# A change to a kernel

A Trainium2 kernel in raw Bass. Each change is traced through the code before it is run; then its result is given, and at the end why.

## The inputs

From the reference program:

~~~python
kernel_name = 'mk_gnn_ffn_d2_gnn_r16_1f936d'
~~~

The reference program's inputs, by name, type and shape:

~~~text
x: float32 [625, 512]
src: int32 [20000]
dst: int32 [20000]
L0_gnn_W_conv: float32 [512, 128]
L0_gnn_b_conv: float32 [128]
L0_gnn_W_lin: float32 [128, 512]
L0_gnn_b_lin: float32 [512]
L0_ffn_Wa: float32 [3, 160, 160]
L0_ffn_ba: float32 [3, 160]
L0_ffn_Ws: float32 [3, 160, 160]
L0_ffn_bs: float32 [3, 160]
L1_gnn_W: float32 [3, 512, 512]
L1_gnn_b: float32 [3, 512]
L1_ffn_Wr: float32 [15, 512]
L1_ffn_br: float32 [15]
L1_ffn_W1: float32 [16, 512, 2048]
L1_ffn_b1: float32 [16, 2048]
L1_ffn_W2: float32 [16, 2048, 512]
L1_ffn_b2: float32 [16, 512]
~~~

## The kernel

This version passes the check below. Parts that the changes do not touch are left out, as marked.

~~~python
from contextlib import ExitStack
import numpy as np
import concourse.bass as bass
from concourse import mybir
F32 = mybir.dt.float32
BF16 = mybir.dt.bfloat16
F16 = mybir.dt.float16
I32 = mybir.dt.int32
U32 = mybir.dt.uint32
ALU = mybir.AluOpType
ACT = mybir.ActivationFunctionType
AX = mybir.AxisListType
N_NODES, DIM, N_EDGES = 625, 512, 20000
NCH = 5
NC = N_NODES // NCH
KD = DIM // 128
HALF = (N_NODES + 1) // 2
NPAD = 2 * HALF
HALVES = ((0, HALF), (HALF, N_NODES))
EPS = 1e-5
RING = 4
GROUP = RING * NC
EG = N_EDGES // GROUP
DW = NC + 1
ACT_D = 2
GE = 160
GM, GT = 128, GE - 128
CASES = 4
NT = CASES + 1
NF = 5
RESULT = 100
NE, HID = 16, 2048
MH = HID // 128
SA, SB_ = 64, 32
SLOTS = SA + SB_
MORE = (N_NODES - 1) // SLOTS
MAX_PAIRS = NE // 2 + -(-MORE // 2)
TAB = 2 * MAX_PAIRS
ROUND = 12582912.0
def build(nc, x, src, dst, Wconv, bconv, Wlin, blin, Wa, ba, Ws, bs, Wg, bg, Wr, br, W1, b1, W2, b2, out):
    ctx = ExitStack()
    with ctx:
        ctx.enter_context(nc.allow_non_contiguous_dma(reason="small bias columns"))
        def sb(name, shape, dt=F32):
            return ctx.enter_context(nc.sbuf_tensor(name, shape, dt))
        def sem(name):
            return ctx.enter_context(nc.semaphore(name))
        w1_sb = [sb(f"w1_{b}", [128, KD, HID]) for b in range(2)]
        w2_sb = [sb(f"w2_{b}", [128, MH, DIM]) for b in range(2)]
        xs = sb("xs", [128, NCH, DIM])
        xn = sb("xn", [128, NCH, DIM])
        XT = sb("XT", [128, 4 * NPAD])
        H = sb("H", [128, NCH * DIM])
        FB = sb("FB", [128, 4 * NPAD])
        C = sb("C", [128, NCH, NPAD])
        G = sb("G", [128, KD * DIM])
# ... lines 57 to 62 left out
        iota = sb("iota", [128, NPAD], F16)
        rev = sb("rev", [128, NCH, 64], F16)
        stats = sb("stats", [128, NCH, 6])
        mv = sb("mv", [128, NCH, 2])
        rstd = sb("rstd", [128, NCH])
# ... lines 68 to 77 left out
        gidx = sb("gidx", [128, NCH], U32)
# ... lines 79 to 84 left out
        P = ctx.enter_context(nc.psum_tensor("P", [128, 8, 512], F32))
        sqd = H[:, 1504:1504 + (ACT_D * DW + 1) // 2].bitcast(BF16)[:, 0:ACT_D * DW].rearrange("p (r n) -> p r n", r=ACT_D)
        assert RING * HALF + RING * DW // 2 <= 1504
        S = H[:, 0:RING * HALF].bitcast(BF16).rearrange("p (r n) -> p r n", r=RING)
        D = H[:, RING * HALF:RING * HALF + RING * DW // 2].bitcast(BF16).rearrange("p (r n) -> p r n", r=RING)
# ... lines 90 to 111 left out
        def ffn_features(layer, t):
            if t < CASES:
                return (FB if layer else XT)[:, t * N_NODES:(t + 1) * N_NODES]
            return H[:, layer * N_NODES:(layer + 1) * N_NODES]
        def ffn_group(g):
            layer, h, t = g // (2 * NT), g // NT % 2, g % NT
            return (layer, t) + HALVES[h]
        bg2_b = FB[:, 0:DIM]
        wr_nat = XT[0:15, 1280:1280 + DIM]
        h_sb = H[:, 0:3 * DIM].rearrange("p (t n) -> p t n", t=3)
        xT = [H[:, 1536 + b * KD * SLOTS:1536 + (b + 1) * KD * SLOTS].rearrange("p (k s) -> p k s", k=KD) for b in range(2)]
        hT = FB[:, 0:MH * SLOTS].rearrange("p (m s) -> p m s", m=MH)
        xr = [XT[0:SLOTS, b * DIM:(b + 1) * DIM] for b in range(2)]
        y_sb = [XT[:, 1024 + b * 384:1024 + (b + 1) * 384] for b in range(2)]
        b1_nat = G[:, 0:256].rearrange("p (h n) -> p h n", h=2)
        b1T = G[:, 256:512]
        bT = [G[:, 512 + b * MH:512 + (b + 1) * MH] for b in range(2)]
        b2g = C[0:NC, :, 0:DIM]
        x_dram = nc.dram_tensor("x_rows", [(TAB + 1) * SLOTS, DIM], F32, kind="Internal").ap()
        y_dram = nc.dram_tensor("y_rows", [TAB * SLOTS, DIM], F32, kind="Internal").ap()
        def sv(at, *dims):
            n = int(np.prod(dims))
            v = small[:, at:at + n]
            names = " ".join(f"d{i}" for i in range(len(dims)))
            if len(dims) > 1:
                v = v.rearrange(f"p ({names}) -> p {names}", **{f"d{i}": d for i, d in enumerate(dims)})
            return v
# ... lines 139 to 150 left out
        s_var, s_std, s_ln = sem("var_ready"), sem("std_ready"), sem("layernorm_ready")
# ... lines 152 to 156 left out
        s_blk, s_h0s = sem("block_counted"), sem("h0_scaled")
        s_sq, s_dis, s_disc, s_A = (sem(n) for n in ("sqrt_degree_ready", "dis_ready", "dis_col", "adjacency_ready"))
        s_dcp = sem("dis_col_product")
        s_agg0, s_agg0c, s_lin, s_x1 = sem("agg0_ready"), sem("agg0_copied"), sem("lin_ready"), sem("x1_ready")
        s_feat, s_fT, s_fTc, s_wmid, s_wmidc = (sem(n) for n in ("feat_ready", "featT", "featT_copied", "wmid_T", "wmid_copied"))
        s_fm, s_fd, s_fa, s_y3 = sem("ffn_mm"), sem("ffn_dve_copied"), sem("ffn_act_copied"), sem("ffn_out_ready")
        s_y3c, s_wint = sem("ffn_out_copied"), sem("win_tail_copied")
        s_xsum = sem("x1_plus_norm")
        s_gh, s_ghc, s_ga, s_gac, s_x3 = (sem(n) for n in ("gnn_h", "gnn_h_copied", "gnn_agg", "gnn_agg_copied", "x3_ready"))
        s_wrT, s_wrTc, s_lg, s_oh, s_rank, s_table = (sem(n) for n in ("wr_T", "wr_T_copied", "logits", "onehot16", "ranks", "table_ready"))
        s_scat, s_b2g, s_b1, s_b1T, s_b1Tc, s_x3b = (sem(n) for n in
            ("rows_scattered", "b2_gathered", "b1_in", "b1_transposed", "b1_copied", "x3_plus_b2"))
        s_xT, s_xTc = sem("tile_transposed"), sem("tile_copied")
        s_h, s_hc, s_hT, s_gelu, s_l2 = (sem(n) for n in ("hidden_bank", "hidden_copied", "hidden_transposed", "gelu_done", "expert_out"))
        s_bTc, s_ycp, s_w1u = sem("tile_bias_copied"), sem("y_copied"), sem("w1_rows_used")
        s_yst = [sem(f"y_stored{b}") for b in range(2)]
        s_gat, s_fin, s_out, s_stored = [sem(f"y_gathered{c}") for c in range(NCH)], sem("final_ready"), sem("out_stored"), sem("all_tiles_stored")
        block = ctx.enter_context(nc.Block())
        def rows16(n):
            return ((0, n // 16 * 16), (n // 16 * 16, n))
        n_zero, n_ffnw = [0], [0]
        @block.sync
        def _(sp):
            for i, e in enumerate((src, dst)):
                sp.dma_start(ei[:, i, :], e.rearrange("(g e) -> g e", e=GROUP)).then_inc(s_edges, 16)
            xv = x.rearrange("(c p) d -> p c d", p=NC)
            for a, b in rows16(NC):
                sp.dma_start(xs[a:b, :, :], xv[a:b]).then_inc(s_x, 16)
            sp.dma_start(wconv, Wconv.rearrange("(k p) n -> p k n", p=128)).then_inc(s_wconv, 16)
            sp.wait_ge(s_zero, 1)
            blk = SLOTS * NCH
            for rows, first in ((x_dram, 0), (y_dram, NE * SLOTS)):
                for at in range(first, rows.shape[0], blk):
                    k = min(blk, rows.shape[0] - at) // SLOTS
                    sp.dma_start(rows[at:at + k * SLOTS, :].rearrange("(p c) n -> p c n", p=SLOTS), xn[0:SLOTS, 0:k, :]).then_inc(s_yz, 16)
                    n_zero[0] += 16
            sp.dma_start(bconv_c[:, :], bconv.rearrange("(p a) -> p a", a=1)).then_inc(s_cols, 16)
            for l in range(2):
                sp.dma_start(bg_c[:, l, :], bg[l, :].rearrange("(k p) -> p k", p=128)).then_inc(s_cols, 16)
            sp.dma_start(br_b[0:NC, :], br.rearrange("(a n) -> a n", a=1).to_broadcast([NC, 15])).then_inc(s_cols, 16)
            for q, (w, b) in enumerate(((Wa, ba), (Ws, bs))):
                loads = [(wnat[:, q, :], w[1, 0:GM, 0:GM]),
# ... lines 199 to 229 left out
            sp.wait_ge(s_blk, NCH)
            sp.dma_start(blin_b[0:NC, :], blin.rearrange("(a n) -> a n", a=1).to_broadcast([NC, DIM])).then_inc(s_blin, 16)
            sp.wait_ge(s_h0, 2)
            sp.dma_start(wlin, Wlin).then_inc(s_wlin, 16)
            sp.wait_ge(s_y3, 3)
            for l in range(3):
# ... lines 236 to 238 left out
                if l == 0:
                    sp.dma_start(bg2_b[0:NC, :], bg[2:3, :].to_broadcast([NC, DIM])).then_inc(s_bg2, 16)
            sp.wait_ge(s_gh, NCH * 3)
            sp.dma_start(b1_nat, b1.rearrange("e (m p) -> (e m) p", p=128).rearrange("(h r) p -> r h p", h=2)).then_inc(s_b1, 16)
            def load_rows(b, i):
                sp.dma_start(xr[b], x_dram[bass.ds(i * SLOTS, SLOTS), :]).then_inc(s_xr[b], 16)
            sp.wait_ge(s_scat, 16 * NCH)
            load_rows(0, 0)
            load_rows(1, 1)
            sp.wait_ge(s_xT, 1)
            load_rows(0, 2)
            pairs = sp.value_load(npairs_t[0:1, 0:1], min_val=NE // 2, max_val=MAX_PAIRS)
            with sp.Fori(0, pairs - 1) as p:
                for b in range(2):
                    done = 2 * p + b + 1
                    e = sp.value_load(tab[0:1, bass.ds(done + 1, 1)], min_val=0, max_val=NE - 1)
                    for k in range(KD):
                        if k < KD - 1:
                            sp.wait_ge(s_w1u, (done - 1) * (KD - 1) + k + 1)
                        else:
                            sp.wait_ge(s_h, done * 3)
                        sp.dma_start(w1_sb[b][:, k, :], W1[bass.ds(e, 1), k * 128:(k + 1) * 128, :].rearrange("a p n -> (a p) n")).then_inc(s_w1[b], 16)
                    sp.wait_ge(s_xT, done + 1)
                    load_rows(1 - b, done + 2)
                    for q in range(4):
                        sp.wait_ge(s_l2, 4 * (done - 1) + q + 1)
                        sp.dma_start(w2_sb[b][:, 4 * q:4 * q + 4, :],
                                     W2[bass.ds(e, 1), q * DIM:(q + 1) * DIM, :].rearrange("a (m p) n -> p (a m) n", p=128)).then_inc(s_w2[b][q], 16)
            for c in range(NCH):
                sp.wait_ge(s_fin, c + 1)
                for i, (a, b) in enumerate(rows16(NC)):
                    sp.dma_start(out[c * NC + a:c * NC + b, :], xs[a:b, c, :]).then_inc(s_out, 16)
            sp.wait_ge(s_out, 16 * 2 * NCH)
        @block.gpsimd
        def _(pool):
            n = [0]
            def link(ins):
                n[0] += 1
                ins.then_inc(s_pool, 1)
                pool.wait_ge(s_pool, n[0])
            nc.gpsimd.iota(iota_i[:, :], pattern=[[1, NPAD]], base=0, channel_multiplier=0).then_inc(s_iota, 1)
            nc.gpsimd.iota(rev_i, pattern=[[0, NCH * 4], [-1, 16]], base=16, channel_multiplier=0).then_inc(s_rev, 1)
            nc.gpsimd.memset(wnat[:, 4, :], 0.0)
            nc.gpsimd.memset(w3_T[:, :, :], 0.0)
            nc.gpsimd.memset(xn[:, :, :], 0.0).then_inc(s_zero, 1)
            link(nc.gpsimd.memset(ident[:, :], 0.0))
            nc.gpsimd.affine_select(out=ident[:, :], in_=ident[:, :], compare_op=ALU.not_equal, fill=1.0, base=0,
                                    pattern=[[-1, 128]], channel_multiplier=1).then_inc(s_ident, 1)
            nc.gpsimd.iota(thr_i[:, :], pattern=[[SLOTS, 16]], base=SLOTS, channel_multiplier=0).then_inc(s_iota, 1)
            nc.gpsimd.memset(ones[:, :], 1.0).then_inc(s_ones, 1)
            link(nc.gpsimd.memset(ones16[:, :], 1.0))
            nc.gpsimd.affine_select(out=tri16[:, :], in_=ones16[:, :], compare_op=ALU.is_gt, fill=0.0, base=0,
                                    pattern=[[1, 128]], channel_multiplier=-1).then_inc(s_ones, 1)
            link(nc.gpsimd.memset(loops[:, :], 0.0))
            nc.gpsimd.affine_select(out=ident16, in_=ident16, compare_op=ALU.not_equal, fill=1.0, base=0,
                                    pattern=[[-1, NC]], channel_multiplier=1).then_inc(s_loops, 1)
            nc.gpsimd.memset(G[:, 1024:1024 + 4 * GE], 0.0).then_inc(s_winz, 1)
            pool.wait_ge(s_blin, 16)
            pool.wait_ge(s_ln, 1)
            nc.gpsimd.tensor_tensor(xs[0:NC, :, :], xs[0:NC, :, :],
                                    blin_b[0:NC, :].unsqueeze(1).to_broadcast([NC, NCH, DIM]), ALU.add).then_inc(s_xb, 1)
            pool.wait_ge(s_ln, 2)
            nc.gpsimd.tensor_tensor(xs[0:NC, :, :], xs[0:NC, :, :], xn[0:NC, :, :], ALU.add).then_inc(s_xsum, 1)
            pool.wait_ge(s_table, 1)
            for c in range(NCH):
                nc.gpsimd.indirect_dma_start(out=x_dram[:, :], out_offset=bass.IndirectOffsetOnAxis(ap=gidx[0:NC, c:c + 1], axis=0),
                                             in_=xn[0:NC, c, :], in_offset=None).then_inc(s_scat, 16)
            for c in range(NCH):
                nc.gpsimd.indirect_dma_start(out=b2g[:, c, :], out_offset=None, in_=b2,
                                             in_offset=bass.IndirectOffsetOnAxis(ap=lidx[0:NC, c:c + 1], axis=0)).then_inc(s_b2g, 16)
            pool.wait_ge(s_b2g, 16 * NCH)
            nc.gpsimd.tensor_tensor(xs[0:NC, :, :], xs[0:NC, :, :], b2g, ALU.add).then_inc(s_x3b, 1)
            pairs = pool.value_load(npairs_t[0:1, 0:1], min_val=NE // 2, max_val=MAX_PAIRS)
            for b in range(2):
                pool.wait_ge(s_yst[b], 96 * pairs + 96)
            pool.sem_inc(s_stored, 1)
            pool.wait_ge(s_stored, 1)
            for c in range(NCH):
                nc.gpsimd.indirect_dma_start(out=xn[0:NC, c, :], out_offset=None, in_=y_dram[:, :],
                                             in_offset=bass.IndirectOffsetOnAxis(ap=gidx[0:NC, c:c + 1], axis=0)).then_inc(s_gat[c], 16)
            for c in range(NCH):
                pool.wait_ge(s_gat[c], 16)
        @block.scalar
        def _(act):
            ln_no = [0]
            def sqrt_var():
                ln_no[0] += 1
                act.wait_ge(s_var, ln_no[0])
                nc.scalar.activation(rstd[0:NC, :], rstd[0:NC, :], ACT.Sqrt).then_inc(s_std, 1)
            tp_no = [0]
            def copy_chunk(c, bank):
                tp_no[0] += 1
                act.wait_ge(s_tp, tp_no[0])
                nc.scalar.activation(XTn[:, :, c * NC:(c + 1) * NC], P[:, bank, 0:KD * NC].rearrange("p (k n) -> p k n", k=KD),
                                     ACT.Copy).then_inc(s_tpc, 1)
            def copy_transposed():
                for c in range(NCH):
                    copy_chunk(c, c)
# ... lines 337 to 356 left out
            for t in range(NCH):
                if t < NCH - 1:
                    target_onehots(t + 1)
                act.wait_ge(s_blk, t + 1)
                nc.scalar.activation(dis_r[0:NC, t * NC:(t + 1) * NC], P[0:NC, 2 * (t % 3) + 1, NC:2 * NC], ACT.Sqrt).then_inc(s_sq, 1)
                if t == 0:
                    act.wait_ge(s_wmid, 1)
# ... lines 364 to 388 left out
            for l in range(2):
                for g in range(2 * KD):
                    m, (a, b) = g // 2, HALVES[g % 2]
                    act.wait_ge(s_ga, l * (2 * KD) + g + 1)
                    nc.scalar.activation(XTn[:, m, a:b], P[:, (5 + g) % 8, 0:b - a], ACT.Relu,
                                         bias=bg_c[:, l, m:m + 1]).then_inc(s_gac, 1)
            sqrt_var()
            copy_transposed()
            act.sem_inc(s_ycp, 1)
            for b in range(2):
                act.sem_inc(s_yst[b], 96)
            act.wait_ge(s_table, 1)
            pairs = act.value_load(npairs_t[0:1, 0:1], min_val=NE // 2, max_val=MAX_PAIRS)
            with act.Fori(0, pairs) as p:
                for b in range(2):
                    i = 2 * p + b
                    act.wait_ge(s_bTc, i + 1)
# ... lines 406 to 412 left out
                    act.wait_ge(s_hT, 3 * i + 3)
                    for m in range(MH):
                        g = nc.scalar.activation(hT[:, m, SA:SLOTS], P[:, 0, m * SB_:(m + 1) * SB_], ACT.Gelu, bias=bT[b][:, m:m + 1])
                        if m % 4 == 3:
                            g.then_inc(s_gelu, 1)
                    act.wait_ge(s_l2, 4 * i + 4)
                    act.wait_ge(s_yst[b], 96 * p + 96)
                    nc.scalar.activation(y_sb[b][:, 256:384], P[:, 5, 0:128], ACT.Copy)
                    nc.scalar.activation(y_sb[b][:, 0:256], P[:, 7, 0:256], ACT.Copy).then_inc(s_ycp, 1)
                    act.wait_ge(s_ycp, i + 2)
                    for g in range(2):
                        act.dma_start(y_dram[bass.ds(i * SLOTS, SA), g * 256:(g + 1) * 256], y_sb[b][g * SA:(g + 1) * SA, 0:256]).then_inc(s_yst[b], 16)
                    for g in range(4):
                        act.dma_start(y_dram[bass.ds(i * SLOTS + SA, SB_), g * 128:(g + 1) * 128], y_sb[b][g * SB_:(g + 1) * SB_, 256:384]).then_inc(s_yst[b], 16)
        @block.tensor
        def _(pe):
            pe.wait_ge(s_ident, 1)
            pe.wait_ge(s_er, 1)
            for i in range(2):
                for j in range(RING):
# ... lines 433 to 436 left out
            for i in range(2):
                mm = nc.tensor.matmul(P[0:1, 7, i * EG:(i + 1) * EG], stats[0:EG, 0, i:i + 1], ident[0:EG, 0:EG], start=True, stop=True)
            mm.then_inc(s_mmrow, 1)
            pe.wait_ge(s_ones, 2)
            pe.wait_ge(s_loops, 1)
            pe.wait_ge(s_range, 1)
            def count_block(t):
                b0 = 2 * (t % 3)
                odd = t % 2
                if t >= 3:
                    pe.wait_ge(s_A, t - 2)
                length = pe.value_load(ranges[0:1, 1, t:t + 1], min_val=1, max_val=EG)
                base = pe.value_load(ranges[0:1, 2, t:t + 1], min_val=0, max_val=NCH * EG)
                nc.tensor.matmul(P[0:NC, b0, 0:4 * NC], ident16, loops[0:NC, 0:4 * NC], start=True, stop=False, skip_group_check=True)
                nc.tensor.matmul(P[0:NC, b0 + 1, 0:2 * NC], ident16, loops[0:NC, 0:2 * NC], start=True, stop=False, skip_group_check=True)
                with pe.Fori(0, length) as u:
                    for j in range(RING):
                        pe.wait_ge(s_onehot, (base + u) * RING + j + 1)
                        if j < ACT_D:
                            pe.wait_ge(s_dhot, (base + u) * ACT_D + ACT_D + j + 1)
                        hot = D[0:NC, j, odd:odd + NC]
                        for m in range(NCH):
                            nc.tensor.matmul(P[0:NC, b0 + m // 4, (m % 4) * NC:(m % 4 + 1) * NC], S[0:NC, j, m * NC:(m + 1) * NC], hot,
                                             start=False, stop=False, skip_group_check=True)
                        nc.tensor.matmul(P[0:NC, b0 + 1, NC:2 * NC], ones16[0:NC, 0:NC], hot,
                                         start=False, stop=False, skip_group_check=True).then_inc(s_used, 1)
                nc.tensor.matmul(P[0:NC, b0 + 1, NC:2 * NC], ones16[0:NC, 0:NC], ident16, start=False, stop=False, skip_group_check=True)
                w = GROUP - t * NC
                nc.tensor.matmul(P[0:NC, b0, 0:4 * NC], ident16, loops[0:NC, w:w + 4 * NC], start=False, stop=True, skip_group_check=True)
                nc.tensor.matmul(P[0:NC, b0 + 1, 0:2 * NC], ident16, loops[0:NC, w + 4 * NC:w + 6 * NC],
                                 start=False, stop=True, skip_group_check=True).then_inc(s_blk, 1)
            def transpose_chunk(c, bank):
                for k in range(KD):
                    t = nc.tensor.transpose(P[:, bank, k * NC:(k + 1) * NC], xn[0:NC, c, k * 128:(k + 1) * 128], ident[0:NC, 0:NC])
                t.then_inc(s_tp, 1)
            def conv_chunk(c, bank, at):
                pe.wait_ge(s_tpc, c + 1)
                for k in range(KD):
                    mm = nc.tensor.matmul(P[0:NC, bank, at:at + 128], XTn[:, k, c * NC:(c + 1) * NC],
                                          wconv[:, k, :], start=(k == 0), stop=(k == KD - 1))
                if c >= 3:
                    mm.then_inc(s_h0, 1)
            count_block(0)
            pe.wait_ge(s_ffnw, n_ffnw[0])
# ... lines 481 to 483 left out
                nc.tensor.transpose(P[:, bank, at:at + 128], wnat[:, k, :], ident[:, :])
            for k in range(KD):
                t = nc.tensor.transpose(P[:, 7, k * 15:(k + 1) * 15], wr_nat[:, k * 128:(k + 1) * 128], ident[0:15, 0:15])
            t.then_inc(s_wmid, 1)
            count_block(1)
            pe.wait_ge(s_wmidc, 3)
            pe.wait_ge(s_ln, 1)
            pe.wait_ge(s_wconv, 16)
            transpose_chunk(0, 6)
            for t in range(2, NCH):
                count_block(t)
                conv_chunk(t - 2, 7, (t - 2) * 128)
                transpose_chunk(t - 1, 6)
            pe.wait_ge(s_A, 4)
            transpose_chunk(4, 0)
            conv_chunk(3, 7, 3 * 128)
            conv_chunk(4, 1, 0)
            ln_no = [1]
            def transpose_norm():
                ln_no[0] += 1
                pe.wait_ge(s_ln, ln_no[0])
                for c in range(NCH):
                    transpose_chunk(c, c)
            pe.wait_ge(s_dis, NCH)
            for c in range(NCH):
                mm = nc.tensor.matmul(P[0:NC, 5, 400 + c:401 + c], dis_r[0:1, c * NC:(c + 1) * NC], ones[0:1, 0:1], start=True, stop=True)
            mm.then_inc(s_dcp, 1)
            pe.wait_ge(s_h0s, 1)
            pe.wait_ge(s_A, NCH)
            for c in range(NCH):
                for i, (a, b) in enumerate(HALVES):
                    mm = nc.tensor.matmul(P[:, 2 + i, 0:b - a], h0[0:NC, c, :], C[0:NC, c, a:b], start=(c == 0), stop=(c == NCH - 1))
                    if c == NCH - 1:
                        mm.then_inc(s_agg0, 1)
            pe.wait_ge(s_agg0c, 2)
            pe.wait_ge(s_wlin, 16)
# ... lines 520 to 530 left out
            for g in range(4 * NT):
# ... lines 532 to 546 left out
                else:
                    nc.tensor.matmul(bank, wmid[:, 4, :], ffn_features(0, CASES)[:, a:b], start=True, stop=False, skip_group_check=True)
                    for c in range(CASES):
                        mm = nc.tensor.matmul(P[c * GT:(c + 1) * GT, g % 8, 0:b - a], wmid[:, 3, c * GT:(c + 1) * GT],
                                              ffn_features(0, c)[:, a:b], start=False, stop=True, skip_group_check=True)
                mm.then_inc(s_fm, 1)
            for h, (a, b) in enumerate(HALVES):
                done = 2 * NT + (h + 1) * NT
# ... lines 555 to 567 left out
            def gnn_h(l):
                pe.wait_ge(s_gw, 16 * (l + 1))
                for c in range(NCH):
                    for k in range(KD):
                        mm = nc.tensor.matmul(P[0:NC, c, :], XTn[:, k, c * NC:(c + 1) * NC], Gw[:, k, :], start=(k == 0), stop=(k == KD - 1))
                    mm.then_inc(s_gh, 1)
            pe.wait_ge(s_tpc, 2 * NCH)
            with pe.Fori(0, 2) as l:
                gnn_h(l)
                pe.wait_ge(s_ghc, l * NCH + NCH)
                for g in range(2 * KD):
                    m, (a, b) = g // 2, HALVES[g % 2]
                    for c in range(NCH):
                        mm = nc.tensor.matmul(P[:, (5 + g) % 8, 0:b - a], Hn[0:NC, c, m * 128:(m + 1) * 128], C[0:NC, c, a:b],
                                              start=(c == 0), stop=(c == NCH - 1))
                    mm.then_inc(s_ga, 1)
                pe.wait_ge(s_gac, l * (2 * KD) + 2 * KD)
            gnn_h(2)
            pe.wait_ge(s_ghc, 3 * NCH)
            for t in range(NCH):
                for c in range(NCH):
                    mm = nc.tensor.matmul(P[0:NC, (5 + t) % 8, :], C[0:NC, c, t * NC:(t + 1) * NC], Hn[0:NC, c, :],
                                          start=(c == 0), stop=(c == NCH - 1))
                mm.then_inc(s_ga, 1)
            pe.wait_ge(s_x3, NCH)
            transpose_norm()
            for c in range(NCH):
                pe.wait_ge(s_tpc, 2 * NCH + c + 1)
                for k in range(KD):
                    mm = nc.tensor.matmul(P[0:NC, 7, c * 15:(c + 1) * 15], XTn[:, k, c * NC:(c + 1) * NC], wr_T[:, k, :],
                                          start=(k == 0), stop=(k == KD - 1))
            mm.then_inc(s_lg, 1)
            pe.wait_ge(s_oh, 1)
            for c in range(NCH):
# ... lines 602 to 604 left out
            for c in range(NCH):
                mm = nc.tensor.matmul(P[0:NC, 6, 128:128 + NE], ones16[0:NC, 0:NC], oh16[0:NC, c, :], start=(c == 0), stop=(c == NCH - 1))
            mm.then_inc(s_rank, 1)
            pe.wait_ge(s_b1, 16)
            for h in range(2):
                t = nc.tensor.transpose(P[:, 5, h * 128:(h + 1) * 128], b1_nat[:, h, :], ident[:, :])
            t.then_inc(s_b1T, 1)
            def transpose_rows(use, b):
                pe.wait_ge(s_xr[b], 16 * use)
                for k in range(KD):
                    t = nc.tensor.transpose(P[:, 6, k * SLOTS:(k + 1) * SLOTS], xr[b][:, k * 128:(k + 1) * 128], ident[0:SLOTS, 0:SLOTS])
                t.then_inc(s_xT, 1)
            pe.wait_ge(s_table, 1)
            transpose_rows(1, 0)
            pairs = pe.value_load(npairs_t[0:1, 0:1], min_val=NE // 2, max_val=MAX_PAIRS)
            with pe.Fori(0, pairs) as p:
                for b in range(2):
                    i = 2 * p + b
                    pe.wait_ge(s_xTc, i + 1)
                    pe.wait_ge(s_w1[b], 16 * KD * (p + 1))
                    w1a = w1_sb[b][:, :, :].rearrange("p k (h j g n) -> p k h g j n", h=2, j=4, g=2)
                    for rd in range(2):
                        for k in range(KD):
                            for g in range(2):
                                mm = nc.tensor.matmul(P[g * SA:(g + 1) * SA, rd, :], xT[b][:, k, 0:SA], w1a[:, k, rd, g],
                                                      start=(k == 0), stop=(k == KD - 1))
                        mm.then_inc(s_h, 1)
                    w1b = w1_sb[b][:, :, :].rearrange("p k (j r n) -> p k r j n", j=4, r=4)
                    for k in range(KD):
# ... lines 634 to 637 left out
                                t = nc.tensor.transpose(P[:, 3 + rd, j * 128:(j + 1) * 128], h_sb[:, rd, j * 128:(j + 1) * 128], ident[:, :])
                            t.then_inc(s_hT, 1)
                        for g in range(4):
                            mm = nc.tensor.matmul(P[g * SB_:(g + 1) * SB_, 2, :], xT[b][:, k, SA:SLOTS], w1b[:, k, g],
                                                  start=(k == 0), stop=(k == KD - 1))
                        mm.then_inc(s_h if k == KD - 1 else s_w1u, 1)
                    transpose_rows(p + 1 + b, 1 - b)
                    def second_a(q):
                        pe.wait_ge(s_w2[b][q], 16 * (p + 1))
                        pe.wait_ge(s_gelu, 8 * i + q + 1)
                        for m in range(4 * q, 4 * q + 4):
                            for g in range(2):
                                nc.tensor.matmul(P[g * SA:(g + 1) * SA, 7, 0:256], hT[:, m, 0:SA], w2_sb[b][:, m, g * 256:(g + 1) * 256],
                                                 start=(m == 0), stop=(m == MH - 1))
                    def second_b(q):
                        pe.wait_ge(s_gelu, 8 * i + 4 + q + 1)
                        for m in range(4 * q, 4 * q + 4):
                            for g in range(4):
                                mm = nc.tensor.matmul(P[g * SB_:(g + 1) * SB_, 5, 0:128], hT[:, m, SA:SLOTS], w2_sb[b][:, m, g * 128:(g + 1) * 128],
                                                      start=(m == 0), stop=(m == MH - 1))
                        mm.then_inc(s_l2, 1)
                    pe.wait_ge(s_ycp, i + 1)
                    second_a(0)
# ... lines 661 to 671 left out
        def _(dve):
            n = [0]
            def link(ins):
                n[0] += 1
                ins.then_inc(s_dve, 1)
                dve.wait_ge(s_dve, n[0])
# ... lines 678 to 681 left out
            nc.vector.tensor_reduce(stats[0:EG, 0, 0:1], er[:, 1, :], AX.X, ALU.min)
            nc.vector.tensor_reduce(stats[0:EG, 0, 1:2], er[:, 1, :], AX.X, ALU.max).then_inc(s_mm, 1)
            dve.wait_ge(s_iota, 2)
            nc.vector.tensor_copy(thr[:, :], thr_i[:, :])
# ... lines 686 to 712 left out
            nc.vector.tensor_copy(ranges[0:1, 1, :], cnt)
            tt(ranges[0:1, 2, :], cum5, cnt, ALU.subtract).then_inc(s_range, 1)
            dve.wait_ge(s_range, 1)
            dve.sem_inc(s_used, RING)
            dve.sem_inc(s_dhot, ACT_D)
            def onehots(t):
                lo_g = dve.value_load(ranges[0:1, 0, t:t + 1], min_val=0, max_val=EG - 1)
                length = dve.value_load(ranges[0:1, 1, t:t + 1], min_val=1, max_val=EG)
                base = dve.value_load(ranges[0:1, 2, t:t + 1], min_val=0, max_val=NCH * EG)
                even = t * NC - t % 2
                with dve.Fori(0, length) as u:
                    for j in range(RING):
                        dve.wait_ge(s_used, (base + u) * RING + j + 1)
                        hot = ts(S[0:NC, j, :], iota[0:NC, :], ef[0:NC, 0, j, bass.ds(lo_g + u, 1)], None, ALU.is_equal)
                        if j >= ACT_D:
                            hot = ts(D[0:NC, j, :], iota[0:NC, even:even + DW], ef[0:NC, 1, j, bass.ds(lo_g + u, 1)], None, ALU.is_equal)
                        hot.then_inc(s_onehot, 1)
            def scale_block(t):
                cols = slice(t * NC, (t + 1) * NC)
                row = dis_r[0:NC, cols]
                dve.wait_ge(s_sq, t + 1)
                nc.vector.reciprocal(row, row).then_inc(s_dis, 1)
                dve.wait_ge(s_dis, t + 1)
                b0 = 2 * (t % 3)
                tt(C[0:NC, 0:4, cols], P[0:NC, b0, 0:4 * NC].rearrange("p (m n) -> p m n", m=4),
                   row.unsqueeze(1).to_broadcast([NC, 4, NC]), ALU.mult)
                tt(C[0:NC, 4, cols], P[0:NC, b0 + 1, 0:NC], row, ALU.mult).then_inc(s_A, 1)
            ln_no = [0]
            def norm(chunk_ready=None):
                for c in range(NCH):
                    if chunk_ready:
                        chunk_ready(c)
                    last = nc.vector.bn_stats(stats[0:NC, c, :], xs[0:NC, c, :])
                link(last)
                for c in range(NCH):
                    last = nc.vector.bn_aggr(mv[0:NC, c, :], stats[0:NC, c, :])
                link(last)
                ts(rstd[0:NC, :], mv[0:NC, :, 1], EPS, None, ALU.add).then_inc(s_var, 1)
                ln_no[0] += 1
                dve.wait_ge(s_std, ln_no[0])
                link(nc.vector.reciprocal(rstd[0:NC, :], rstd[0:NC, :]))
                for c in range(NCH):
                    last = ts(xn[0:NC, c, :], xs[0:NC, c, :], mv[0:NC, c, 0:1], rstd[0:NC, c:c + 1], ALU.subtract, ALU.mult)
                last.then_inc(s_ln, 1)
            onehots(0)
            dve.wait_ge(s_x, 32)
            dve.wait_ge(s_yz, n_zero[0])
            norm()
            for t in range(1, NCH):
                onehots(t)
# ... lines 763 to 767 left out
            dve.wait_ge(s_h0c, 2)
            tt(h0[0:NC], h0[0:NC], dis_c[0:NC, :].unsqueeze(2).to_broadcast([NC, NCH, 128]), ALU.mult).then_inc(s_h0s, 1)
            dve.wait_ge(s_xb, 1)
            def x1_chunk(c):
                dve.wait_ge(s_lin, c + 1)
                tt(xs[0:NC, c, :], xs[0:NC, c, :], P[0:NC, c, :], ALU.add).then_inc(s_x1, 1)
                dve.wait_ge(s_x1, c + 1)
            norm(x1_chunk)
            dve.wait_ge(s_ln, 2)
            dve.wait_ge(s_win, 16 * 20)
            nc.vector.tensor_copy(win_tail[0:2 * NF], win[0:2 * NF, :, GM:GE]).then_inc(s_wint, 1)
            gt, mx, t1 = sv(0, NCH, 64), sv(320, 4 * NCH), sv(340, 4 * NCH)
            m3, madd, msub, act2, nadd = sv(380, NCH, 3), sv(400, NCH), sv(405, NCH), sv(410, NCH), sv(415, NCH)
            stt(gt[0:NC], xn[0:NC, :, 16:80], 0.5, rev[0:NC, :, :], ALU.is_gt, ALU.mult)
            ts(m3[0:NC], xn[0:NC, :, 0:3], 0.5, None, ALU.is_gt)
# ... lines 783 to 786 left out
            stt(feat[0:NC, :, 0:2, :].rearrange("p c f s -> p c (f s)"), mx[0:NC, :].rearrange("p (c g) -> p c g", g=4), 0.0,
                t1[0:NC, :].rearrange("p (c g) -> p c g", g=4), ALU.is_gt, ALU.mult).then_inc(s_feat, 1)
            link(tt(madd[0:NC, :], m3[0:NC, :, 0], m3[0:NC, :, 1], ALU.mult))
            link(tt(nadd[0:NC, :], m3[0:NC, :, 0], madd[0:NC, :], ALU.subtract))
# ... lines 791 to 803 left out
            dve.wait_ge(s_y3, 1)
            ts(y3T[:, 0:HALF], P[0:2 * CASES, 4, 0:HALF], b3_c[:, 0:1], None, ALU.add).then_inc(s_y3c, 1)
            dve.wait_ge(s_y3, 3)
            y3 = P[0:NC, 6, 0:2 * CASES * NCH].rearrange("p (c n) -> p c n", c=NCH)
# ... lines 808 to 823 left out
            with dve.Fori(0, 3) as l:
                for c in range(NCH):
                    dve.wait_ge(s_gh, l * NCH + c + 1)
                    ts(Hn[0:NC, c, :], P[0:NC, c, :], dis_c[0:NC, c:c + 1], None, ALU.mult).then_inc(s_ghc, 1)
            dve.wait_ge(s_bg2, 16)
            def x3_chunk(c):
                dve.wait_ge(s_ga, 4 * KD + c + 1)
                link(tt(xn[0:NC, c, :], P[0:NC, (5 + c) % 8, :], bg2_b[0:NC, :], ALU.add))
                stt(xs[0:NC, c, :], xn[0:NC, c, :], 0.0, xs[0:NC, c, :], ALU.max, ALU.add).then_inc(s_x3, 1)
                dve.wait_ge(s_x3, c + 1)
            norm(x3_chunk)
            bits = sv(0, NCH, 15)
            level = [None, sv(80, NCH, 2), sv(90, NCH, 4), sv(110, NCH, 8), leaf]
            dve.wait_ge(s_lg, 1)
            dve.wait_ge(s_cols, 16 * 4)
            link(tt(bits[0:NC], P[0:NC, 7, 0:NCH * 15].rearrange("p (c n) -> p c n", n=15),
                    br_b[0:NC, :].unsqueeze(1).to_broadcast([NC, NCH, 15]), ALU.add))
# ... lines 841 to 862 left out
            def picked(to, values):
                link(tt(pick[0:NC], leaf[0:NC], values, ALU.mult))
                link(nc.vector.tensor_reduce(to[0:NC, :], pick[0:NC], AX.X, ALU.add))
            picked(rk, P[0:NC, 6, 0:NCH * NE].rearrange("p (c e) -> p c e", e=NE))
            picked(ce, cumx[0:NC, :].unsqueeze(1).to_broadcast([NC, NCH, NE]))
            picked(le, iota[0:NC, 0:NE].unsqueeze(1).to_broadcast([NC, NCH, NE]))
            link(tt(ce[0:NC, :], ce[0:NC, :], le[0:NC, :], ALU.subtract))
            link(stt(ge[0:NC, :], rk[0:NC, :], float(SLOTS), ce[0:NC, :], ALU.is_ge, ALU.mult))
            link(tt(ge[0:NC, :], ge[0:NC, :], le[0:NC, :], ALU.add))
            nc.vector.tensor_copy(lidx[0:NC, :], le[0:NC, :])
            stt(gidx[0:NC, :], ge[0:NC, :], float(SLOTS), rk[0:NC, :], ALU.mult, ALU.add)
            nc.vector.tensor_copy(eid[0:1, 0:NE], iota[0:1, 0:NE])
            link(tt(cmpq[0:1], cum[0:1, :].unsqueeze(1).to_broadcast([1, TAB - NE, NE]),
                    iota[0:1, 0:TAB - NE].unsqueeze(2).to_broadcast([1, TAB - NE, NE]), ALU.is_le))
            link(nc.vector.tensor_reduce(eid[0:1, NE:TAB], cmpq[0:1], AX.X, ALU.add))
            ts(tab[0:1, :], eid[0:1, :], float(NE - 1), None, ALU.min)
            link(ts(more[0:1, 0:4], iota[0:1, 0:4], 2.0, cum[0:1, NE - 1:NE], ALU.mult, ALU.is_lt))
            link(nc.vector.tensor_reduce(more[0:1, 4:5], more[0:1, 0:4], AX.X, ALU.add))
            ts(npairs_t[0:1, :], more[0:1, 4:5], float(NE // 2), None, ALU.add).then_inc(s_table, 1)
            dve.wait_ge(s_b1T, 1)
            nc.vector.tensor_copy(b1T, P[:, 5, 0:256]).then_inc(s_b1Tc, 1)
            def copy_inputs(i, b):
                dve.wait_ge(s_xT, i + 1)
                nc.vector.tensor_copy(xT[b], P[:, 6, 0:KD * SLOTS].rearrange("p (k s) -> p k s", k=KD)).then_inc(s_xTc, 1)
            dve.wait_ge(s_table, 1)
            copy_inputs(0, 0)
            dve.wait_ge(s_b1Tc, 1)
            pairs = dve.value_load(npairs_t[0:1, 0:1], min_val=NE // 2, max_val=MAX_PAIRS)
            with dve.Fori(0, pairs) as p:
                for b in range(2):
                    i = 2 * p + b
                    e = dve.value_load(tab[0:1, bass.ds(i, 1)], min_val=0, max_val=NE - 1)
                    for t in range(2):
                        dve.wait_ge(s_h, 3 * i + t + 1)
                        nc.vector.tensor_copy(h_sb[:, t, :], P[:, t, :]).then_inc(s_hc, 1)
                    nc.vector.tensor_copy(bT[b], b1T[:, bass.ds(e * MH, MH)]).then_inc(s_bTc, 1)
                    dve.wait_ge(s_h, 3 * i + 3)
                    nc.vector.tensor_copy(h_sb[:, 2, :], P[:, 2, :]).then_inc(s_hc, 1)
                    copy_inputs(i + 1, 1 - b)
            dve.wait_ge(s_x3b, 1)
            for c in range(NCH):
                dve.wait_ge(s_gat[c], 16)
                tt(xs[0:NC, c, :], xs[0:NC, c, :], xn[0:NC, c, :], ALU.add).then_inc(s_fin, 1)
_INS = ["x", "src", "dst", "L0_gnn_W_conv", "L0_gnn_b_conv", "L0_gnn_W_lin", "L0_gnn_b_lin", "L0_ffn_Wa", "L0_ffn_ba",
        "L0_ffn_Ws", "L0_ffn_bs", "L1_gnn_W", "L1_gnn_b", "L1_ffn_Wr", "L1_ffn_br", "L1_ffn_W1", "L1_ffn_b1",
        "L1_ffn_W2", "L1_ffn_b2"]
def kernel(**inputs):
# ... lines 910 to 915 left out
    for name in _INS:
        a = _np.ascontiguousarray(inputs[name])
        arrays[f"in_{name}"] = a
        args.append(nc.dram_tensor(f"in_{name}", a.shape, _mybir.dt.from_np(a.dtype), kind="ExternalInput").ap())
    args.append(nc.dram_tensor("out_0", (N_NODES, DIM), _mybir.dt.float32, kind="ExternalOutput").ap())
# ... lines 921 to 924 left out
~~~

## The check

Each version is built for the chip and then run in the instruction-level simulator with its race detector on. The run must end, and the outputs must be finite and agree with the reference within bounds. A version can fail by a data race, a semaphore race, a deadlock, NaN or inf, wrong values, a read of memory that it has not written, or a refusal by the build. The simulator fills memory that was never written with NaN and refuses most reads of bytes that still belong to an earlier tile.

## Change 1, to the kernel above

~~~diff
--- before.py
+++ after.py
@@ -123,6 +123,7 @@
         hT = FB[:, 0:MH * SLOTS].rearrange("p (m s) -> p m s", m=MH)
         xr = [XT[0:SLOTS, b * DIM:(b + 1) * DIM] for b in range(2)]
         y_sb = [XT[:, 1024 + b * 384:1024 + (b + 1) * 384] for b in range(2)]
+        sel = XT[:, 1792:1792 + NCH * SLOTS].rearrange("p (c s) -> p c s", c=NCH)
         b1_nat = G[:, 0:256].rearrange("p (h n) -> p h n", h=2)
         b1T = G[:, 256:512]
         bT = [G[:, 512 + b * MH:512 + (b + 1) * MH] for b in range(2)]
@@ -160,6 +161,7 @@
         s_agg0, s_agg0c, s_lin, s_x1 = sem("agg0_ready"), sem("agg0_copied"), sem("lin_ready"), sem("x1_ready")
         s_feat, s_fT, s_fTc, s_wmid, s_wmidc = (sem(n) for n in ("feat_ready", "featT", "featT_copied", "wmid_T", "wmid_copied"))
         s_fm, s_fd, s_fa, s_y3 = sem("ffn_mm"), sem("ffn_dve_copied"), sem("ffn_act_copied"), sem("ffn_out_ready")
+        s_keys, s_sel = sem("row_keys_ready"), sem("tile0_selector_ready")
         s_y3c, s_wint = sem("ffn_out_copied"), sem("win_tail_copied")
         s_xsum = sem("x1_plus_norm")
         s_gh, s_ghc, s_ga, s_gac, s_x3 = (sem(n) for n in ("gnn_h", "gnn_h_copied", "gnn_agg", "gnn_agg_copied", "x3_ready"))
@@ -172,6 +174,8 @@
         s_yst = [sem(f"y_stored{b}") for b in range(2)]
         s_gat, s_fin, s_out, s_stored = [sem(f"y_gathered{c}") for c in range(NCH)], sem("final_ready"), sem("out_stored"), sem("all_tiles_stored")
         block = ctx.enter_context(nc.Block())
+        ALL_CHUNKS = ((0, NCH),)
+        LAST_CHUNKS = ((0, 3), (3, 4), (4, 5))
         def rows16(n):
             return ((0, n // 16 * 16), (n // 16 * 16, n))
         n_zero, n_ffnw = [0], [0]
@@ -243,9 +247,7 @@
             def load_rows(b, i):
                 sp.dma_start(xr[b], x_dram[bass.ds(i * SLOTS, SLOTS), :]).then_inc(s_xr[b], 16)
             sp.wait_ge(s_scat, 16 * NCH)
-            load_rows(0, 0)
             load_rows(1, 1)
-            sp.wait_ge(s_xT, 1)
             load_rows(0, 2)
             pairs = sp.value_load(npairs_t[0:1, 0:1], min_val=NE // 2, max_val=MAX_PAIRS)
             with sp.Fori(0, pairs - 1) as p:
@@ -294,12 +296,12 @@
                                     pattern=[[-1, NC]], channel_multiplier=1).then_inc(s_loops, 1)
             nc.gpsimd.memset(G[:, 1024:1024 + 4 * GE], 0.0).then_inc(s_winz, 1)
             pool.wait_ge(s_blin, 16)
-            pool.wait_ge(s_ln, 1)
+            pool.wait_ge(s_ln, NCH)
             nc.gpsimd.tensor_tensor(xs[0:NC, :, :], xs[0:NC, :, :],
                                     blin_b[0:NC, :].unsqueeze(1).to_broadcast([NC, NCH, DIM]), ALU.add).then_inc(s_xb, 1)
-            pool.wait_ge(s_ln, 2)
+            pool.wait_ge(s_ln, 2 * NCH)
             nc.gpsimd.tensor_tensor(xs[0:NC, :, :], xs[0:NC, :, :], xn[0:NC, :, :], ALU.add).then_inc(s_xsum, 1)
-            pool.wait_ge(s_table, 1)
+            pool.wait_ge(s_keys, 1)
             for c in range(NCH):
                 nc.gpsimd.indirect_dma_start(out=x_dram[:, :], out_offset=bass.IndirectOffsetOnAxis(ap=gidx[0:NC, c:c + 1], axis=0),
                                              in_=xn[0:NC, c, :], in_offset=None).then_inc(s_scat, 16)
@@ -308,9 +310,10 @@
                                              in_offset=bass.IndirectOffsetOnAxis(ap=lidx[0:NC, c:c + 1], axis=0)).then_inc(s_b2g, 16)
             pool.wait_ge(s_b2g, 16 * NCH)
             nc.gpsimd.tensor_tensor(xs[0:NC, :, :], xs[0:NC, :, :], b2g, ALU.add).then_inc(s_x3b, 1)
+            pool.wait_ge(s_table, 1)
             pairs = pool.value_load(npairs_t[0:1, 0:1], min_val=NE // 2, max_val=MAX_PAIRS)
             for b in range(2):
-                pool.wait_ge(s_yst[b], 96 * pairs + 96)
+                pool.wait_ge(s_yst[b], 32 * pairs + 32)
             pool.sem_inc(s_stored, 1)
             pool.wait_ge(s_stored, 1)
             for c in range(NCH):
@@ -320,11 +323,12 @@
                 pool.wait_ge(s_gat[c], 16)
         @block.scalar
         def _(act):
-            ln_no = [0]
-            def sqrt_var():
-                ln_no[0] += 1
-                act.wait_ge(s_var, ln_no[0])
-                nc.scalar.activation(rstd[0:NC, :], rstd[0:NC, :], ACT.Sqrt).then_inc(s_std, 1)
+            batch_no = [0]
+            def sqrt_var(batches=ALL_CHUNKS):
+                for first, end in batches:
+                    batch_no[0] += 1
+                    act.wait_ge(s_var, batch_no[0])
+                    nc.scalar.activation(rstd[0:NC, first:end], rstd[0:NC, first:end], ACT.Sqrt).then_inc(s_std, 1)
             tp_no = [0]
             def copy_chunk(c, bank):
                 tp_no[0] += 1
@@ -392,11 +396,11 @@
                     act.wait_ge(s_ga, l * (2 * KD) + g + 1)
                     nc.scalar.activation(XTn[:, m, a:b], P[:, (5 + g) % 8, 0:b - a], ACT.Relu,
                                          bias=bg_c[:, l, m:m + 1]).then_inc(s_gac, 1)
-            sqrt_var()
+            sqrt_var(LAST_CHUNKS)
             copy_transposed()
             act.sem_inc(s_ycp, 1)
             for b in range(2):
-                act.sem_inc(s_yst[b], 96)
+                act.sem_inc(s_yst[b], 32)
             act.wait_ge(s_table, 1)
             pairs = act.value_load(npairs_t[0:1, 0:1], min_val=NE // 2, max_val=MAX_PAIRS)
             with act.Fori(0, pairs) as p:
@@ -416,14 +420,14 @@
                         if m % 4 == 3:
                             g.then_inc(s_gelu, 1)
                     act.wait_ge(s_l2, 4 * i + 4)
-                    act.wait_ge(s_yst[b], 96 * p + 96)
+                    act.wait_ge(s_yst[b], 32 * p + 32)
                     nc.scalar.activation(y_sb[b][:, 256:384], P[:, 5, 0:128], ACT.Copy)
                     nc.scalar.activation(y_sb[b][:, 0:256], P[:, 7, 0:256], ACT.Copy).then_inc(s_ycp, 1)
                     act.wait_ge(s_ycp, i + 2)
-                    for g in range(2):
-                        act.dma_start(y_dram[bass.ds(i * SLOTS, SA), g * 256:(g + 1) * 256], y_sb[b][g * SA:(g + 1) * SA, 0:256]).then_inc(s_yst[b], 16)
-                    for g in range(4):
-                        act.dma_start(y_dram[bass.ds(i * SLOTS + SA, SB_), g * 128:(g + 1) * 128], y_sb[b][g * SB_:(g + 1) * SB_, 256:384]).then_inc(s_yst[b], 16)
+                    act.dma_start(y_dram[bass.ds(i * SLOTS, SA), :].rearrange("s (g n) -> g s n", g=2),
+                                  y_sb[b][:, 0:256].rearrange("(g s) n -> g s n", g=2)).then_inc(s_yst[b], 16)
+                    act.dma_start(y_dram[bass.ds(i * SLOTS + SA, SB_), :].rearrange("s (g n) -> g s n", g=4),
+                                  y_sb[b][:, 256:384].rearrange("(g s) n -> g s n", g=4)).then_inc(s_yst[b], 16)
         @block.tensor
         def _(pe):
             pe.wait_ge(s_ident, 1)
@@ -487,7 +491,7 @@
             t.then_inc(s_wmid, 1)
             count_block(1)
             pe.wait_ge(s_wmidc, 3)
-            pe.wait_ge(s_ln, 1)
+            pe.wait_ge(s_ln, NCH)
             pe.wait_ge(s_wconv, 16)
             transpose_chunk(0, 6)
             for t in range(2, NCH):
@@ -501,8 +505,8 @@
             ln_no = [1]
             def transpose_norm():
                 ln_no[0] += 1
-                pe.wait_ge(s_ln, ln_no[0])
                 for c in range(NCH):
+                    pe.wait_ge(s_ln, (ln_no[0] - 1) * NCH + c + 1)
                     transpose_chunk(c, c)
             pe.wait_ge(s_dis, NCH)
             for c in range(NCH):
@@ -614,8 +618,13 @@
                 for k in range(KD):
                     t = nc.tensor.transpose(P[:, 6, k * SLOTS:(k + 1) * SLOTS], xr[b][:, k * 128:(k + 1) * 128], ident[0:SLOTS, 0:SLOTS])
                 t.then_inc(s_xT, 1)
+            pe.wait_ge(s_sel, 1)
+            for k in range(KD):
+                for c in range(NCH):
+                    mm = nc.tensor.matmul(P[:, 6, k * SLOTS:(k + 1) * SLOTS], xn[0:NC, c, k * 128:(k + 1) * 128], sel[0:NC, c, :],
+                                          start=(c == 0), stop=(c == NCH - 1))
+            mm.then_inc(s_xT, 1)
             pe.wait_ge(s_table, 1)
-            transpose_rows(1, 0)
             pairs = pe.value_load(npairs_t[0:1, 0:1], min_val=NE // 2, max_val=MAX_PAIRS)
             with pe.Fori(0, pairs) as p:
                 for b in range(2):
@@ -641,7 +650,7 @@
                             mm = nc.tensor.matmul(P[g * SB_:(g + 1) * SB_, 2, :], xT[b][:, k, SA:SLOTS], w1b[:, k, g],
                                                   start=(k == 0), stop=(k == KD - 1))
                         mm.then_inc(s_h if k == KD - 1 else s_w1u, 1)
-                    transpose_rows(p + 1 + b, 1 - b)
+                    transpose_rows(p + 1, 1 - b)
                     def second_a(q):
                         pe.wait_ge(s_w2[b][q], 16 * (p + 1))
                         pe.wait_ge(s_gelu, 8 * i + q + 1)
@@ -737,23 +746,23 @@
                 tt(C[0:NC, 0:4, cols], P[0:NC, b0, 0:4 * NC].rearrange("p (m n) -> p m n", m=4),
                    row.unsqueeze(1).to_broadcast([NC, 4, NC]), ALU.mult)
                 tt(C[0:NC, 4, cols], P[0:NC, b0 + 1, 0:NC], row, ALU.mult).then_inc(s_A, 1)
-            ln_no = [0]
-            def norm(chunk_ready=None):
-                for c in range(NCH):
-                    if chunk_ready:
-                        chunk_ready(c)
-                    last = nc.vector.bn_stats(stats[0:NC, c, :], xs[0:NC, c, :])
-                link(last)
-                for c in range(NCH):
-                    last = nc.vector.bn_aggr(mv[0:NC, c, :], stats[0:NC, c, :])
-                link(last)
-                ts(rstd[0:NC, :], mv[0:NC, :, 1], EPS, None, ALU.add).then_inc(s_var, 1)
-                ln_no[0] += 1
-                dve.wait_ge(s_std, ln_no[0])
-                link(nc.vector.reciprocal(rstd[0:NC, :], rstd[0:NC, :]))
-                for c in range(NCH):
-                    last = ts(xn[0:NC, c, :], xs[0:NC, c, :], mv[0:NC, c, 0:1], rstd[0:NC, c:c + 1], ALU.subtract, ALU.mult)
-                last.then_inc(s_ln, 1)
+            batch_no = [0]
+            def norm(chunk_ready=None, batches=ALL_CHUNKS):
+                for first, end in batches:
+                    for c in range(first, end):
+                        if chunk_ready:
+                            chunk_ready(c)
+                        last = nc.vector.bn_stats(stats[0:NC, c, :], xs[0:NC, c, :])
+                    link(last)
+                    for c in range(first, end):
+                        last = nc.vector.bn_aggr(mv[0:NC, c, :], stats[0:NC, c, :])
+                    link(last)
+                    ts(rstd[0:NC, first:end], mv[0:NC, first:end, 1], EPS, None, ALU.add).then_inc(s_var, 1)
+                    batch_no[0] += 1
+                    dve.wait_ge(s_std, batch_no[0])
+                    link(nc.vector.reciprocal(rstd[0:NC, first:end], rstd[0:NC, first:end]))
+                    for c in range(first, end):
+                        ts(xn[0:NC, c, :], xs[0:NC, c, :], mv[0:NC, c, 0:1], rstd[0:NC, c:c + 1], ALU.subtract, ALU.mult).then_inc(s_ln, 1)
             onehots(0)
             dve.wait_ge(s_x, 32)
             dve.wait_ge(s_yz, n_zero[0])
@@ -773,7 +782,7 @@
                 tt(xs[0:NC, c, :], xs[0:NC, c, :], P[0:NC, c, :], ALU.add).then_inc(s_x1, 1)
                 dve.wait_ge(s_x1, c + 1)
             norm(x1_chunk)
-            dve.wait_ge(s_ln, 2)
+            dve.wait_ge(s_ln, 2 * NCH)
             dve.wait_ge(s_win, 16 * 20)
             nc.vector.tensor_copy(win_tail[0:2 * NF], win[0:2 * NF, :, GM:GE]).then_inc(s_wint, 1)
             gt, mx, t1 = sv(0, NCH, 64), sv(320, 4 * NCH), sv(340, 4 * NCH)
@@ -831,7 +840,7 @@
                 link(tt(xn[0:NC, c, :], P[0:NC, (5 + c) % 8, :], bg2_b[0:NC, :], ALU.add))
                 stt(xs[0:NC, c, :], xn[0:NC, c, :], 0.0, xs[0:NC, c, :], ALU.max, ALU.add).then_inc(s_x3, 1)
                 dve.wait_ge(s_x3, c + 1)
-            norm(x3_chunk)
+            norm(x3_chunk, LAST_CHUNKS)
             bits = sv(0, NCH, 15)
             level = [None, sv(80, NCH, 2), sv(90, NCH, 4), sv(110, NCH, 8), leaf]
             dve.wait_ge(s_lg, 1)
@@ -870,7 +879,10 @@
             link(stt(ge[0:NC, :], rk[0:NC, :], float(SLOTS), ce[0:NC, :], ALU.is_ge, ALU.mult))
             link(tt(ge[0:NC, :], ge[0:NC, :], le[0:NC, :], ALU.add))
             nc.vector.tensor_copy(lidx[0:NC, :], le[0:NC, :])
-            stt(gidx[0:NC, :], ge[0:NC, :], float(SLOTS), rk[0:NC, :], ALU.mult, ALU.add)
+            link(stt(key[0:NC, :], ge[0:NC, :], float(SLOTS), rk[0:NC, :], ALU.mult, ALU.add))
+            nc.vector.tensor_copy(gidx[0:NC, :], key[0:NC, :]).then_inc(s_keys, 1)
+            tt(sel[0:NC], iota[0:NC, 0:SLOTS].unsqueeze(1).to_broadcast([NC, NCH, SLOTS]),
+               key[0:NC, :].unsqueeze(2).to_broadcast([NC, NCH, SLOTS]), ALU.is_equal).then_inc(s_sel, 1)
             nc.vector.tensor_copy(eid[0:1, 0:NE], iota[0:1, 0:NE])
             link(tt(cmpq[0:1], cum[0:1, :].unsqueeze(1).to_broadcast([1, TAB - NE, NE]),
                     iota[0:1, 0:TAB - NE].unsqueeze(2).to_broadcast([1, TAB - NE, NE]), ALU.is_le))
~~~

### Trace

1. The diff, hunk by hunk.
- `sel` names XT columns 1792 to 2272 as [128, 5, 96].
- `s_keys` and `s_sel` are new semaphores.
- `ALL_CHUNKS` and `LAST_CHUNKS` are batch tables.
- SP: `load_rows(0, 0)` and `sp.wait_ge(s_xT, 1)` go.
- Pool: `s_ln` thresholds are multiplied by 5; the scatters wait for `s_keys` in place of `s_table`; `s_table` is waited for before the pair load; `s_yst` thresholds become 32.
- ACT: square roots run per batch; the pre-increment of `s_yst` is 32; six y stores become two with three-dimensional patterns.
- PE: `s_ln` thresholds, tile 0 built in bank 6 by matmuls with `sel`, and `transpose_rows(p + 1, 1 - b)`.
- DVE: batched `norm`, `key`, `gidx` copied from it, `sel`.

2. Does `sel` fit and miss its neighbours? XT has 4*626 = 2504 columns, and 1792+480 = 2272. `y_sb` ends at 1024+768 = 1792 and `xr` ends at 1024. The definition of XTn is in omitted lines; if it lies in XT, its last readers are the router matmuls. DVE writes `sel` after `dve.wait_ge(s_lg, 1)`, whose increment is on the last of those matmuls. No overlap is left open. `key` is assigned in no printed line, and lines 841 to 862 are omitted, so its declaration is not judged.

3. Batched `norm`. DVE batches number 1, 2, 3, then 4, 5, 6. ACT goes through one batch, one batch, one batch, then (0,3), (3,4), (4,5), also 1 to 6, so `s_var` and `s_std` pair up. Each chunk increments `s_ln`, giving 5, 10, 15, 20. Pool waits for 5 and 10. In the last `transpose_norm`, PE waits for 15+c+1 if `ln_no` is 4, which fits one earlier call and one more increment of `ln_no` in the omitted part. Can a transpose into bank 0 or 1 meet an x3 read of the same bank? `pe.wait_ge(s_x3, NCH)` comes first, so chunk 4's read of bank 1 is over. The batch loop closes.

4. Tile 0 through `sel`. For each k, five matmuls have K=125, M=128, N=96 and write bank 6 columns k*96 to k*96+96. `start=(c == 0)` clears the bits of the whole bank, but groups run one after another, and the Trainium skill's PSUM page says only bits are cleared, not data. Earlier k results therefore stay. Absent rows give 0, as the zeroed x_rows would. Are the ranks in bank 6 still being read by DVE? `picked(rk, P[0:NC, 6, ...])` is linked before `key` and `sel`, and PE waits for `s_sel`. `xn` is only overwritten by the final gathers, after `s_stored`. This holds.

5. Row buffers. Buffer 0 now receives tile 2 as use 1 and buffer 1 receives tile 1 as use 1. At i=0, `transpose_rows(1, 1)` takes tile 1; at i=1, `transpose_rows(1, 0)` takes tile 2; at i=2, use 2 of buffer 1 takes tile 3, loaded by `load_rows(1 - b, done + 2)` with done=1 after `s_xT` reaches 2. For general p, use p+1 is right for both. `s_xT` gets its first count from the selector matmul, so `copy_inputs(0, 0)` works. The counts agree.

6. The moved Pool wait. Pool starts its scatters on `s_keys`, incremented by the `gidx` copy. `lidx` is written before the linked `key` instruction on the same engine, so it is finished by then. Pool itself reads `npairs_t` only after the new `pool.wait_ge(s_table, 1)`. Pool is covered, but other engines may have relied on the scatter to imply the table.

7. Which engine did? SP's printed sequence is now:
`sp.wait_ge(s_scat, 16 * NCH)`, `load_rows(1, 1)`, `load_rows(0, 2)`, `pairs = sp.value_load(npairs_t[0:1, 0:1], ...)`.
Before the change, `s_scat` reached 80 only after Pool's `wait_ge(s_table, 1)`; in addition `s_xT` reached 1 only after PE's `wait_ge(s_table, 1)`. Both paths to `s_table` are gone: the scatter follows `s_keys`, and the `s_xT` wait was deleted. `load_rows` contains no wait.

8. Where is `npairs_t` written? DVE first does the `gidx` copy with `s_keys`, then `sel`, then `eid`, `cmpq`, the reduction, `tab`, two `more` instructions and last `ts(npairs_t[0:1, :], ...).then_inc(s_table, 1)`. SP's knowledge of DVE stops at the `gidx` copy. Could an omitted SP wait supply it? The omitted SP lines stand before the `s_gh` wait; a wait on `s_table` there, ahead of or among the G weight loads that PE's `gnn_h` needs, would stop the program, since the table needs the later layers. The stretch from `s_gh` to the load is printed whole. So SP's read and DVE's write have no order.

9. The first pass of SP's loop makes it worse: `e = sp.value_load(tab[0:1, bass.ds(done + 1, 1)], ...)` also precedes any wait in the body. `tab` is written after `s_keys` as well. In time, five scatters take microseconds while DVE has a handful of small instructions left, so the values are likely to be right in a run; that supplies no ordering for a race detector.

10. Y stores. Counts: 2*16 = 32 per tile, preset 32; tile p waits for 32p+32, and Pool for 32*pairs+32. These agree. The source `y_sb[b][:, 0:256].rearrange("(g s) n -> g s n", g=2)` has dim 0 stepping 64 partitions and dim 1 stepping one partition. The Trainium skill's DMA page warns that a non-leading dim stepping whole partitions builds and runs, yet mis-addresses on the chip. Whether the simulator follows the flat reading or the chip's is not stated, so wrong values are a possibility. The stores run well after SP's loads.

11. Weighing. The unordered reads of `npairs_t` and `tab` on SP exist on every schedule and come earlier than the first y store. The y-store pattern is a second, less certain fault. The forecast is a data race, met at SP's load of the pair count against DVE's write of it.

Verdict before the run: it fails with a data race (chance of passing: 8 in 100).

### Result

The version was refused by the build.

~~~text
AssertionError: Cannot rearrange SBTensorHandle or PSumTensorHandle across different partitions
  line 933, in kernel: build(nc, *args)
  line 324, in build: @block.scalar
  line 428, in _: y_sb[b][:, 0:256].rearrange("(g s) n -> g s n", g=2)).then_inc(s_yst[b], 16)
~~~

## Trying a fix

The build refused the y-store pattern of step 10 at line 428: it splits `y_sb` partitions, and the g=4 store repeats it. Slicing each group needs six stores, hence 96 counts. Steps 7 to 9 found the hidden fault: SP reads `npairs_t` and `tab` without waiting for `s_table`; that wait is supplied.

~~~diff
--- before.py
+++ after.py
@@ -250,4 +250,5 @@
             load_rows(1, 1)
             load_rows(0, 2)
+            sp.wait_ge(s_table, 1)
             pairs = sp.value_load(npairs_t[0:1, 0:1], min_val=NE // 2, max_val=MAX_PAIRS)
             with sp.Fori(0, pairs - 1) as p:
@@ -314,5 +315,5 @@
             pairs = pool.value_load(npairs_t[0:1, 0:1], min_val=NE // 2, max_val=MAX_PAIRS)
             for b in range(2):
-                pool.wait_ge(s_yst[b], 32 * pairs + 32)
+                pool.wait_ge(s_yst[b], 96 * pairs + 96)
             pool.sem_inc(s_stored, 1)
             pool.wait_ge(s_stored, 1)
@@ -401,5 +402,5 @@
             act.sem_inc(s_ycp, 1)
             for b in range(2):
-                act.sem_inc(s_yst[b], 32)
+                act.sem_inc(s_yst[b], 96)
             act.wait_ge(s_table, 1)
             pairs = act.value_load(npairs_t[0:1, 0:1], min_val=NE // 2, max_val=MAX_PAIRS)
@@ -421,12 +422,12 @@
                             g.then_inc(s_gelu, 1)
                     act.wait_ge(s_l2, 4 * i + 4)
-                    act.wait_ge(s_yst[b], 32 * p + 32)
+                    act.wait_ge(s_yst[b], 96 * p + 96)
                     nc.scalar.activation(y_sb[b][:, 256:384], P[:, 5, 0:128], ACT.Copy)
                     nc.scalar.activation(y_sb[b][:, 0:256], P[:, 7, 0:256], ACT.Copy).then_inc(s_ycp, 1)
                     act.wait_ge(s_ycp, i + 2)
-                    act.dma_start(y_dram[bass.ds(i * SLOTS, SA), :].rearrange("s (g n) -> g s n", g=2),
-                                  y_sb[b][:, 0:256].rearrange("(g s) n -> g s n", g=2)).then_inc(s_yst[b], 16)
-                    act.dma_start(y_dram[bass.ds(i * SLOTS + SA, SB_), :].rearrange("s (g n) -> g s n", g=4),
-                                  y_sb[b][:, 256:384].rearrange("(g s) n -> g s n", g=4)).then_inc(s_yst[b], 16)
+                    for g in range(2):
+                        act.dma_start(y_dram[bass.ds(i * SLOTS, SA), g * 256:(g + 1) * 256], y_sb[b][g * SA:(g + 1) * SA, 0:256]).then_inc(s_yst[b], 16)
+                    for g in range(4):
+                        act.dma_start(y_dram[bass.ds(i * SLOTS + SA, SB_), g * 128:(g + 1) * 128], y_sb[b][g * SB_:(g + 1) * SB_, 256:384]).then_inc(s_yst[b], 16)
         @block.tensor
         def _(pe):
~~~

Each y store now slices partitions without splitting them, and six increments of 16 match the 96 in the preset and both waits. SP's pair count and table loads follow DVE's last table write; DVE needs nothing from SP's loop before it, so the wait cannot deadlock. The main risk is `key`, which no printed line assigns, with the selector region's earlier accesses in left-out lines a smaller one. Chance of passing: 80 in 100.

The patched version passed the check.

The run confirms that the patched version builds and passes; it was not run on a chip. The patch cures the refusal, and with it gives up the merge of six stores into two and its count of 32. The new `s_table` wait restores an order that SP had before. No run tested the stores without the wait, so no run shows that the wait is needed; the case for it rests on reading the code. The pass also shows that `key`, which no printed line assigns, is assigned in the left-out lines. The build's message gave the refusal at line 428; step 10 had found only a risk of wrong values there.

## Why change 1 failed

The deciding rule is the builder's: an SBUF or PSUM handle may not be rearranged across partitions. It agrees with the Trainium skill's DMA page in that a DMA takes the partitions of its SBUF side from dim 0 alone. Before the change each store took one partition slice, such as `y_sb[b][g * SA:(g + 1) * SA, 0:256]`, so no dim was split.

For the second fault the rule is that a load on one engine needs a wait that follows the other engine's write. SP had that order through Pool's and PE's waits for `s_table`.

On a chip. The build refuses this version, so no program exists and nothing reaches a chip.

The trace in hindsight. Step 10 found the deciding line and its partition step, then left it as possible wrong values. It took the DMA page's "builds and runs" for the build's behaviour and never asked whether the builder accepts splitting an SBUF partition dim; that sentence does not fit this builder's message. The printed kernel gave a clue: the old stores sliced partitions, and the printed SBUF rearranges keep `p` whole.

Step 11 then ranked by run order, although a build refusal precedes any run, and so its forecast of a data race as the result was false.

Steps 7 to 9 name a second fault: SP's loads of `npairs_t` and `tab` lost their order after `s_table`. No run shows it, since the failing version was refused before any race check. The patched version does not have it: `sp.wait_ge(s_table, 1)` before the pair load restores that order.

To carry over. When several DMAs are merged into one, check each SBUF-side `rearrange` for a split of the partition dim: this builder refuses it, and the blocking belongs in separate DMAs or on the DRAM side. Rank a possible build refusal ahead of any fault that needs a run.
